# A change to a kernel

A Trainium2 kernel in raw Bass. Each change is traced through the code before it is run; then its result is given, and at the end why.

## The inputs

The reference program's inputs, by name, type and shape:

~~~text
L0_attn_x: float32 [2, 512, 256]
L0_attn_Wq: float32 [3, 256, 256]
L0_attn_Wk: float32 [3, 256, 256]
L0_attn_Wv: float32 [3, 256, 256]
L0_attn_fc_w: float32 [256, 256]
L0_attn_fc_b: float32 [256]
L0_ffn_W_up: float32 [1024, 256]
L0_ffn_W_gate: float32 [1024, 256]
L0_ffn_W_down: float32 [256, 1024]
L1_attn_W_Q: float32 [16, 256, 128]
L1_attn_W_K: float32 [16, 256, 128]
L1_attn_W_V: float32 [16, 256, 128]
L1_attn_W_O: float32 [16, 128, 256]
L1_attn_b_Q: float32 [16, 128]
L1_attn_b_K: float32 [16, 128]
L1_attn_b_V: float32 [16, 128]
L1_attn_b_O: float32 [256]
L1_ffn_weight: float32 [256, 256]
L1_ffn_bias: float32 [256]
~~~

## The kernel

This version passes the check below. Parts that the changes do not touch are left out, as marked.

~~~python
from contextlib import ExitStack
import concourse.bass as bass
from concourse import mybir
F32 = mybir.dt.float32
F32R = mybir.dt.float32r
BF16 = mybir.dt.bfloat16
ALU = mybir.AluOpType
ACT = mybir.ActivationFunctionType
AX = mybir.AxisListType
RADD = bass.bass_isa.ReduceOp.add
P = 128
D = 256
KD = D // P
HALVES = 2
SEQ = 512
CT = SEQ // P
TILES = HALVES * CT
EPS = 1e-5
H0 = 3
DE = 1024
ECH = DE // P
FFN_STEPS = HALVES * ECH
H1 = 16
DH = 128
PAIRS = H1 // 2
WINDOWS = 2 * H1
QSCALE = float(1.0 / (DH ** 0.5))
MASKED = -1e30
W_COLS = KD * 2 * DH
PACK = 4 * W_COLS + 6
QMAX = 127.0
QMIN = -128.0
ROUND = 1.5 * 2.0 ** 23
def build(nc, x, wq0, wk0, wv0, fcT, fcb, wupT, wgateT, wdownT, pack1, bo1, qw, qb, out):
    ctx = ExitStack()
    with ctx:
        def sb(name, shape, dt=F32, where=ctx):
            return where.enter_context(nc.sbuf_tensor(name, shape, dt))
        def sem(name):
            return ctx.enter_context(nc.semaphore(name))
        X = sb("X", [P, TILES, D])
        XN = sb("XN", [P, CT, D])
        XT_hi = sb("XT_hi", [P, KD, HALVES * SEQ], F32R)
        XT_lo = sb("XT_lo", [P, KD, HALVES * SEQ], F32R)
        ident = sb("ident", [P, P])
        ident_b = sb("ident_b", [P, P], BF16)
        ones = sb("ones", [P, P])
        causal = sb("causal", [P, P], BF16)
        neg_half = sb("neg_half", [P, CT])
        fcb_bc = sb("fcb_bc", [P, D])
        bo_bc = sb("bo_bc", [P, D])
        qb_bc = sb("qb_bc", [P, D])
        ws_bc = sb("ws_bc", [P, D])
        wqT = sb("wqT", [P, KD, D], BF16)
        ln_st = sb("ln_st", [P, CT, 6])
        ln_mv = sb("ln_mv", [P, CT, 2])
        ln_ve = sb("ln_ve", [P, CT])
        ln_rs = sb("ln_rs", [P, CT])
        T_up = sb("T_up", [P, KD, DE], F32R)
        T_gate = sb("T_gate", [P, KD, DE], F32R)
        T_down = sb("T_down", [P, ECH, D], F32R)
        w_abs = sb("w_abs", [P, 3])
        w_sum = sb("w_sum", [P, 3])
        tscale = sb("tscale", [P, 3])
        thalf = sb("thalf", [P, 3])
        tnhalf = sb("tnhalf", [P, 3])
# ... lines 67 to 100 left out
        SIL = sb("SIL", [P, 3, SEQ])
        HID = sb("HID", [P, 3, SEQ])
# ... lines 103 to 107 left out
        K_lo = sb("K_lo", [P, 2, SEQ], F32R)
        V_hi = sb("V_hi", [P, TILES, 2 * DH], F32R)
        V_lo = sb("V_lo", [P, TILES, 2 * DH], F32R)
        PR = sb("PR", [P, CT, SEQ])
        PT_hi = sb("PT_hi", [P, CT, SEQ], F32R)
# ... lines 113 to 115 left out
        nmax1 = sb("nmax1", [P, CT])
        sum1 = sb("sum1", [P, CT])
        rec1 = sb("rec1", [P, CT])
        xam = sb("xam", [P, CT])
        xs = sb("xs", [P, CT])
        xinv = sb("xinv", [P, CT])
        XQ1 = sb("XQ1", [P, CT, D])
        XQ2 = sb("XQ2", [P, CT, D])
        XQ_b = sb("XQ_b", [P, CT, D], BF16)
        XQT = sb("XQT", [P, CT, KD, P], BF16)
        Yq = sb("Yq", [P, CT, D])
        OUT = sb("OUT", [P, TILES, D])
        bank = [ctx.enter_context(nc.psum_tensor(f"bank{i}", [P, 512], F32)) for i in range(8)]
        ld_x = [sem(f"ld_x{b}") for b in range(HALVES)]
        ld_qk0, ld_v0, ld_bias, ld_qw = sem("ld_qk0"), sem("ld_v0"), sem("ld_bias"), sem("ld_qw")
        ld_w = [sem(f"ld_w{i}") for i in range(3)]
        ld_pack = sem("ld_pack")
        st_out = sem("st_out")
        pool_step, consts = sem("pool_step"), sem("consts")
        ln_stats, ln_aggr, ln_var = sem("ln_stats"), sem("ln_aggr"), sem("ln_var")
        ln_rstd, ln_norm = sem("ln_rstd"), sem("ln_norm")
        xt_psum, xt_hi, xt_lo = sem("xt_psum"), sem("xt_hi"), sem("xt_lo")
        x_biased, x_added = sem("x_biased"), sem("x_added")
        qw_step, qw_diag = sem("qw_step"), sem("qw_diag")
        pj0_psum, pj0_hi, pj0_done = sem("pj0_psum"), sem("pj0_hi"), sem("pj0_done")
        s0_psum, s0_max, s0_exp = sem("s0_psum"), sem("s0_max"), sem("s0_exp")
        e0_hi, e0_lo, r0 = sem("e0_hi"), sem("e0_lo"), sem("r0")
        o0_psum = sem("o0_psum")
        t_abs, t_sum, t_step, t_neg, t_ready = (sem(n) for n in ("t_abs", "t_sum", "t_step", "t_neg", "t_ready"))
        up_psum, gate_psum, silu_done, prod_done = (sem(n) for n in ("up_psum", "gate_psum", "silu_done", "prod_done"))
        hid_hi, hid_lo, down_done = sem("hid_hi"), sem("hid_lo"), sem("down_done")
        wa_hi, wa_dve, wa_pool = sem("wa_hi"), sem("wa_dve"), sem("wa_pool")
        wb_dve, wb_pool = sem("wb_dve"), sem("wb_pool")
        pj_psum, pj_hi, pj_lo = sem("pj_psum"), sem("pj_hi"), sem("pj_lo")
        s_psum, s_max, s_exp, s_rec, p_norm = (sem(n) for n in ("s_psum", "s_max", "s_exp", "s_rec", "p_norm"))
        t_psum, pt_hi, t_free = sem("t_psum"), sem("pt_hi"), sem("t_free")
        z_psum, z_hi, z_free = sem("z_psum"), sem("z_hi"), sem("z_free")
        o_psum, o_free = sem("o_psum"), sem("o_free")
        q_step, q_ready, qt_psum, qt_done, y_psum, y_scaled, y_done = (
            sem(n) for n in ("q_step", "q_ready", "qt_psum", "qt_done", "y_psum", "y_scaled", "y_done"))
        block = ctx.enter_context(nc.Block())
        LN_BANKS = {0: (0, 1), 1: (6, 7), 2: (0, 1), 3: (0, 1), 4: (0, 1), 5: (4, 5)}
        GF_USES = 2 * H0
        WS_USE, WQT_USE = GF_USES, GF_USES + 1
        def y_use(s, j):
            return GF_USES + 2 + (j if s == 0 else 2 + 6 * (s - 1) + CT + j)
        def v_use(s, m):
            return GF_USES + 4 + 6 * s + m
        def pj0_bank(use):
            return bank[3 + use % 3]
        def q_bank(t):
            return bank[3 * (t % 2)][:].bitcast(BF16)
        def split_mm(pe, dst, a_hi, a_lo, b_hi, b_lo, first, last, share=False):
            pe.matmul(dst, a_hi, b_hi, start=first, stop=False, skip_group_check=share)
            pe.matmul(dst, a_hi, b_lo, start=False, stop=False, skip_group_check=share)
            return pe.matmul(dst, a_lo, b_hi, start=False, stop=last, skip_group_check=share)
        def half_cols(b, c=0, n=CT):
            return slice(b * SEQ + c * P, b * SEQ + (c + n) * P)
        @block.sync
        def _(sp):
            sp.dma_start(X[:, 0:CT, :], x[0].rearrange("(c p) d -> p c d", p=P)).then_inc(ld_x[0], 16)
            sp.dma_start(X[:, CT:TILES, :], x[1].rearrange("(c p) d -> p c d", p=P)).then_inc(ld_x[1], 16)
            sp.dma_start(Wv_sb[:], wv0.rearrange("h (k p) e -> p (h k) e", p=P)).then_inc(ld_v0, 16)
            sp.dma_start(fcT_sb[:], fcT.rearrange("(k p) o -> p k o", p=P)).then_inc(ld_v0, 16)
            for i, w in enumerate((wupT, wgateT)):
                sp.dma_start(wraw[:, i, :].rearrange("p (k e) -> p k e", k=KD),
                             w.rearrange("(k p) e -> p k e", p=P)).then_inc(ld_w[i], 16)
            sp.dma_start(wraw[:, 2, :].rearrange("p (k d) -> p k d", k=ECH),
                         wdownT.rearrange("(k p) d -> p k d", p=P)).then_inc(ld_w[2], 16)
            sp.dma_start(stage[:], pack1[0]).then_inc(ld_pack, 16)
            with sp.Fori(1, PAIRS) as p:
                sp.wait_ge(wb_dve, p)
                sp.wait_ge(wb_pool, p)
                sp.dma_start(stage[:], pack1[p]).then_inc(ld_pack, 16)
            for b in range(HALVES):
                for c in range(CT):
                    t = CT * b + c
                    sp.wait_ge(y_done, t + 1)
                    sp.dma_start(out[b, c * P:(c + 1) * P, :], OUT[:, t, :]).then_inc(st_out, 16)
            sp.wait_ge(st_out, 16 * TILES)
        @block.tensor
        def _(pe):
            def layernorm_turn(k):
                b = k % 2
                b0, b1 = LN_BANKS[k]
                for c in range(CT):
                    pe.wait_ge(ln_norm, CT * k + c + 1)
                    for j, bk in enumerate((b0, b1)):
                        mm = pe.transpose(bank[bk][:, c * P:(c + 1) * P], XN[:, c, j * P:(j + 1) * P], ident[:])
                mm.then_inc(xt_psum, 1)
            pe.wait_ge(consts, 1)
            for g in range(GF_USES):
                h = g % H0
                pe.wait_ge(*((ld_qk0, 32) if g < H0 else (ld_v0, 32)))
                if g >= 3:
                    pe.wait_ge(pj0_done, g - 2)
# ... lines 212 to 235 left out
            def project_y(s):
                b, h = divmod(s, H0)
                pe.wait_ge(xt_lo, 2 * (b + 1))
                for j in range(KD):
                    use = y_use(s, j)
                    pe.wait_ge(pj0_done, use - 2)
                    for k in range(KD):
                        mm = split_mm(pe, pj0_bank(use)[:], GF_hi[:, h, k, j * P:(j + 1) * P],
                                      GF_lo[:, h, k, j * P:(j + 1) * P], XT_hi[:, k, half_cols(b)],
                                      XT_lo[:, k, half_cols(b)], k == 0, k == KD - 1)
                    mm.then_inc(pj0_psum, 1)
            def scores0(s, m):
                b, h = divmod(s, H0)
                i = CT * s + m
                if i >= 3:
                    pe.wait_ge(s0_exp, i - 2)
                for k in range(KD):
                    mm = split_mm(pe, bank[i % 3][:], XT_hi[:, k, half_cols(b, m, 1)], XT_lo[:, k, half_cols(b, m, 1)],
                                  Y_hi[:, k, :], Y_lo[:, k, :], k == 0, k == KD - 1)
                mm.then_inc(s0_psum, 1)
            def values0(s, m):
                b, h = divmod(s, H0)
                use = v_use(s, m)
                pe.wait_ge(pj0_done, use - 2)
                for k in range(KD):
                    mm = split_mm(pe, pj0_bank(use)[:, 0:D], XT_hi[:, k, half_cols(b, m, 1)],
                                  XT_lo[:, k, half_cols(b, m, 1)], GF_hi[:, H0 + h, k, :], GF_lo[:, H0 + h, k, :],
                                  k == 0, k == KD - 1)
                mm.then_inc(pj0_psum, 1)
# ... lines 265 to 307 left out
            def down(q):
                b, e = divmod(q, ECH)
                pe.wait_ge(hid_lo, q + 1)
                if e == 0:
                    pe.wait_ge(x_added, CT * (HALVES + b))
                for c in range(CT):
                    dst = bank[6 + c // 2][:, (c % 2) * D:(c % 2 + 1) * D]
                    pe.matmul(dst, HID_hi[:, q % 3, c * P:(c + 1) * P], T_down[:, e, :],
                              start=(e == 0 and c % 2 == 0), stop=False, skip_group_check=True)
                    mm = pe.matmul(dst, HID_lo[:, q % 3, c * P:(c + 1) * P], T_down[:, e, :],
                                   start=False, stop=(e == ECH - 1), skip_group_check=True)
                mm.then_inc(down_done, 1)
            layernorm_turn(2)
# ... lines 321 to 329 left out
            for q in range(FFN_STEPS - 2, FFN_STEPS):
                down(q)
                if q == FFN_STEPS - 2:
                    layernorm_turn(4)
            def project_qk(w, ww, which):
                b, h = divmod(ww % 4, 2)
                use3 = 3 * ww + which
                pe.wait_ge(pj_lo, 3 * w + which - 1)
                for k in range(KD):
                    cols = slice(h * DH, (h + 1) * DH)
                    mm = split_mm(pe, bank[use3 % 2][:], W_hi[:, which, k, cols], W_lo[:, which, k, cols],
                                  XT_hi[:, k, half_cols(b)], XT_lo[:, k, half_cols(b)], k == 0, k == KD - 1)
                mm.then_inc(pj_psum, 1)
            def project_v(w, ww):
                b, part = divmod(ww % 4, 2)
                use3 = 3 * ww + 2
                pe.wait_ge(pj_lo, 3 * w + 1)
                for i in range(2):
                    c = 2 * part + i
                    for k in range(KD):
                        mm = split_mm(pe, bank[use3 % 2][:, i * 2 * DH:(i + 1) * 2 * DH],
                                      XT_hi[:, k, half_cols(b, c, 1)], XT_lo[:, k, half_cols(b, c, 1)],
                                      W_hi[:, 2, k, :], W_lo[:, 2, k, :], k == 0, k == KD - 1)
                mm.then_inc(pj_psum, 1)
            def scores(w, ww, c):
                slot = ww % 2
                if c == 0:
                    pe.wait_ge(pj_lo, 3 * w + 2)
                if not (isinstance(w, int) and w == 0 and c < 2):
                    pe.wait_ge(s_exp, 4 * w + c - 1)
                n = max((c + 1) * P, 2 * P)
                dst = bank[2 + c % 2]
                cols = slice(c * P, (c + 1) * P)
                pe.matmul(dst[:, 0:n], Q_hi[:, slot, cols], K_hi[:, slot, 0:n], start=True, stop=False)
                pe.matmul(dst[:, cols], ident_b[:], causal[:], start=False, stop=False, skip_group_check=True)
                pe.matmul(dst[:, 0:n], Q_hi[:, slot, cols], K_lo[:, slot, 0:n], start=False, stop=False)
                pe.matmul(dst[:, 0:n], Q_lo[:, slot, cols], K_hi[:, slot, 0:n], start=False,
                          stop=True).then_inc(s_psum, 1)
            def turn(w, c):
                pe.wait_ge(p_norm, 4 * w + c + 1)
                pe.wait_ge(t_free, 4 * w + c + 1)
                for j in range(c + 1):
                    mm = pe.transpose(bank[4 + c % 2][:, j * P:(j + 1) * P], PR[:, c, j * P:(j + 1) * P], ident[:])
                mm.then_inc(t_psum, 1)
            def attend(w, ww, p):
                b, h = divmod(ww, 2)
                pe.wait_ge(t_free, 4 * w + 6)
                pe.wait_ge(z_free, w + 1)
                if h == 0:
                    pe.wait_ge(pj_lo, 12 * p + 6 * (b + 1))
                for j in range(CT):
                    q0 = min(j * P, SEQ - 2 * P)
                    v = (slice(None), CT * b + j, slice(h * DH, (h + 1) * DH))
                    mm = split_mm(pe, bank[6][:, q0:SEQ], V_hi[v], V_lo[v], PT_hi[:, j, q0:SEQ], PT_lo[:, j, q0:SEQ],
                                  j == 0, j == CT - 1, share=True)
                mm.then_inc(z_psum, 1)
            def project_out(p, b):
                pe.wait_ge(wb_dve, p + 1)
                pe.wait_ge(wb_pool, p + 1)
                pe.wait_ge(z_free, 4 * p + 2 * b + 3)
                for r in range(2):
                    pe.wait_ge(o_free, 4 * p + 2 * b + r + 1)
                    for i in range(2):
                        cols = slice((2 * r + i) * P, (2 * r + i + 1) * P)
                        for h in range(2):
                            mm = split_mm(pe, bank[7][:, i * D:(i + 1) * D], Z_hi[:, h, cols], Z_lo[:, h, cols],
                                          WO_hi[:, h, :], WO_lo[:, h, :], h == 0, h == 1)
                    mm.then_inc(o_psum, 1)
            def pair(p, last):
                for ww in range(4):
                    w = 4 * p + ww
                    ahead = not (last and ww >= 2)
                    for c in range(CT):
                        turn(w, c)
                        if not (last and ww == 3):
                            scores(w + 1, ww + 1, c)
                    if ahead:
                        if ww == 2:
                            pe.wait_ge(wa_dve, p + 2)
                            pe.wait_ge(wa_pool, p + 2)
                        project_qk(w + 2, ww + 2, 0)
                    attend(w, ww, p)
                    if ahead:
                        project_qk(w + 2, ww + 2, 1)
                        project_v(w + 2, ww + 2)
                    if ww % 2 == 1:
                        project_out(p, ww // 2)
                    if last and ww == 3:
                        int8_linear(0)
            def int8_linear(b):
                for c in range(CT):
                    t = CT * b + c
                    pe.wait_ge(q_ready, t + 1)
                    if t >= 2:
                        pe.wait_ge(qt_done, t - 1)
                    turned = q_bank(t)
                    for k in range(KD):
                        mm = pe.transpose(turned[:, k * P:(k + 1) * P],
                                          XQ_b[:, c, k * P:(k + 1) * P], ident_b[:])
                    mm.then_inc(qt_psum, 1)
                for c in range(CT):
                    t = CT * b + c
                    pe.wait_ge(qt_done, t + 1)
                    if t >= 2:
                        pe.wait_ge(y_scaled, t - 1)
                    for k in range(KD):
                        mm = pe.matmul(bank[1 + t % 2][:, 0:D], XQT[:, c, k, :], wqT[:, k, :],
                                       start=(k == 0), stop=(k == KD - 1))
                    mm.then_inc(y_psum, 1)
            pe.wait_ge(wa_dve, 1)
            pe.wait_ge(wa_pool, 1)
            pe.wait_ge(xt_lo, 10)
            for w in range(2):
                for which in range(2):
                    use = 3 * w + which
                    if use < 2:
# ... lines 446 to 450 left out
                        mm.then_inc(pj_psum, 1)
                    else:
                        project_qk(w, w, which)
                project_v(w, w)
            pe.wait_ge(gate_psum, FFN_STEPS)
            pe.wait_ge(prod_done, FFN_STEPS)
# ... lines 457 to 460 left out
            with pe.Fori(0, PAIRS - 1) as p:
                pair(p, False)
            pair(PAIRS - 1, True)
            int8_linear(1)
        @block.scalar
        def _(act):
# ... lines 467 to 469 left out
            for dst, row in ((fcb_bc, fcb), (bo_bc, bo1), (qb_bc, qb)):
                act.dma_start(dst[:], row.rearrange("(a d) -> a d", a=1).to_broadcast([P, D])).then_inc(ld_bias, 16)
            def layernorm_hi(k):
                b = k % 2
                act.wait_ge(xt_psum, k + 1)
                for j, bk in enumerate(LN_BANKS[k]):
                    act.copy(XT_hi[:, j, half_cols(b)], bank[bk][:]).then_inc(xt_hi, 1)
            for g in range(GF_USES):
                act.wait_ge(pj0_psum, g + 1)
                act.mul(GF_hi[:, g, :, :].rearrange("p k e -> p (k e)"), pj0_bank(g)[:],
                        1.0 / D ** 0.5 if g < H0 else 1.0 / H0).then_inc(pj0_hi, 1)
            layernorm_hi(0)
            layernorm_hi(1)
            def y_hi(s):
                for j in range(KD):
                    use = y_use(s, j)
                    act.wait_ge(pj0_psum, use + 1)
                    act.copy(Y_hi[:, j, :], pj0_bank(use)[:]).then_inc(pj0_hi, 1)
            y_hi(0)
            for s in range(HALVES * H0):
                def exp0(m):
                    i = CT * s + m
                    act.wait_ge(s0_max, i + 1)
                    if s > 0:
                        act.wait_ge(e0_lo, CT * (s - 1) + m + 1)
                    act.activation(E0[:, m, :], bank[i % 3][:], ACT.Exp, bias=nmax0[:, m:m + 1], scale=1.0,
                                   accum_out=sum0[:, m:m + 1]).then_inc(s0_exp, 1)
                def v_hi(m):
                    use = v_use(s, m)
                    act.wait_ge(pj0_psum, use + 1)
                    act.wait_ge(r0, CT * s + m + 1)
                    act.activation(V0_hi[:, m, :], pj0_bank(use)[:, 0:D], ACT.Copy,
                                   scale=rec0[:, m:m + 1]).then_inc(pj0_hi, 1)
# ... lines 503 to 510 left out
            def silu(q):
                act.wait_ge(up_psum, q + 1)
                if q >= 3:
                    act.wait_ge(prod_done, q - 2)
                act.activation(SIL[:, q % 3, :], bank[2 + q % 2][:], ACT.Silu, scale=tscale[:, 0:1]).then_inc(silu_done, 1)
            def hidden_hi(q):
                act.wait_ge(prod_done, q + 1)
                if q >= 3:
                    act.wait_ge(down_done, q - 2)
                act.copy(HID_hi[:, q % 3, :], HID[:, q % 3, :]).then_inc(hid_hi, 1)
            layernorm_hi(2)
            act.wait_ge(t_step, 2)
# ... lines 523 to 529 left out
            layernorm_hi(4)
            def project_hi(w, ww, which):
                b, h = divmod(ww % 4, 2)
                use3 = 3 * ww + which
                act.wait_ge(pj_psum, 3 * w + which + 1)
                src = bank[use3 % 2][:]
                if which == 2:
                    t0 = CT * b + 2 * h
                    ins = act.copy(V_hi[:, t0:t0 + 2, :].rearrange("p t e -> p (t e)"), src)
                else:
                    dst = (Q_hi, K_hi)[which][:, ww % 2, :]
                    ins = act.activation(dst, src, ACT.Identity, bias=bqk[:, 2 * which + h:2 * which + h + 1], scale=1.0)
                ins.then_inc(pj_hi, 1)
            def exp1(w, c):
                act.wait_ge(s_max, 4 * w + c + 1)
                act.activation(PR[:, c, 0:(c + 1) * P], bank[2 + c % 2][:, 0:(c + 1) * P], ACT.Exp,
                               bias=nmax1[:, c:c + 1], scale=1.0, accum_out=sum1[:, c:c + 1]).then_inc(s_exp, 1)
            def probs_hi(w, c):
                act.wait_ge(t_psum, 4 * w + c + 1)
                act.copy(PT_hi[:, 0:c + 1, c * P:(c + 1) * P],
                         bank[4 + c % 2][:, 0:(c + 1) * P].rearrange("p (j q) -> p j q", q=P)).then_inc(pt_hi, 1)
            def z_high(w, h):
                act.wait_ge(z_psum, w + 1)
                act.activation(Z_hi[:, h, :], bank[6][:], ACT.Identity, bias=bv[:, h:h + 1], scale=1.0).then_inc(z_hi, 1)
            act.wait_ge(wa_dve, 1)
            for w in range(2):
                for which in range(3):
                    project_hi(w, w, which)
            for c in range(CT):
                exp1(0, c)
            layernorm_hi(5)
            act.wait_ge(wb_dve, 1)
            def pair(p, last):
                for ww in range(4):
                    w = 4 * p + ww
                    ahead = not (last and ww >= 2)
                    for c in range(CT):
                        probs_hi(w, c)
                        if not (last and ww == 3):
                            exp1(w + 1, c)
                    if ahead:
                        if ww == 2:
                            act.wait_ge(wa_dve, p + 2)
                        project_hi(w + 2, ww + 2, 0)
                    if ww == 0:
                        act.wait_ge(wb_dve, p + 1)
                    z_high(w, ww % 2)
                    if ahead:
                        project_hi(w + 2, ww + 2, 1)
                        project_hi(w + 2, ww + 2, 2)
            with act.Fori(0, PAIRS - 1) as p:
                pair(p, False)
            pair(PAIRS - 1, True)
            for t in range(TILES):
                act.wait_ge(qt_psum, t + 1)
                c = t % CT
                if t >= CT:
                    act.wait_ge(y_psum, t - CT + 1)
                act.copy(XQT[:, c, :, :].rearrange("p k n -> p (k n)"),
                         q_bank(t)[:, 0:D]).then_inc(qt_done, 1)
        @block.gpsimd
        def _(pool):
            pool.memset(ident[:], 0.0).then_inc(pool_step, 1)
            pool.memset(causal[:], 0.0).then_inc(pool_step, 1)
            pool.memset(ones[:], 1.0).then_inc(pool_step, 1)
            pool.memset(neg_half[:], -0.5).then_inc(pool_step, 1)
            pool.wait_ge(pool_step, 4)
            pool.affine_select(out=ident[:], in_=ident[:], compare_op=ALU.not_equal, fill=1.0, base=0,
                               pattern=[[-1, P]], channel_multiplier=1).then_inc(pool_step, 1)
            pool.affine_select(out=causal[:], in_=causal[:], compare_op=ALU.is_ge, fill=MASKED, base=0,
                               pattern=[[-1, P]], channel_multiplier=1).then_inc(pool_step, 1)
            pool.wait_ge(pool_step, 6)
            pool.tensor_copy(ident_b[:], ident[:]).then_inc(consts, 1)
            def rstd(k):
                pool.wait_ge(ln_var, k + 1)
                pool.tensor_tensor(ln_rs[:], ln_ve[:], neg_half[:], ALU.pow).then_inc(ln_rstd, 1)
            def add_bias(k, bias):
                b = k % 2
                pool.wait_ge(ln_norm, CT * (k + 1))
                for c in range(CT):
                    t = CT * b + c
                    pool.tensor_tensor(X[:, t, :], X[:, t, :], bias[:], ALU.add).then_inc(x_biased, 1)
            rstd(0)
            pool.wait_ge(ld_bias, 48)
            rstd(1)
            add_bias(0, fcb_bc)
            add_bias(1, fcb_bc)
            for s in range(HALVES * H0):
                for m in range(CT):
                    pool.wait_ge(e0_hi, CT * s + m + 1)
                    pool.tensor_tensor(E0_lo[:, m, :], E0[:, m, :], E0_hi[:, m, :], ALU.subtract).then_inc(e0_lo, 1)
                if s == 1:
                    pool.wait_ge(t_abs, 3)
                    nc.gpsimd.partition_all_reduce(w_sum[:], w_abs[:], P, RADD).then_inc(t_sum, 1)
                if s == H0:
                    rstd(2)
            rstd(3)
            def split_a(p):
                pool.wait_ge(wa_hi, 2 * p + 2)
                for i in range(1, 3):
                    last = pool.tensor_tensor(W_lo[:, i, :, :].rearrange("p k e -> p (k e)"),
                                              stage[:, i * W_COLS:(i + 1) * W_COLS],
                                              W_hi[:, i, :, :].rearrange("p k e -> p (k e)"), ALU.subtract)
                last.then_inc(wa_pool, 1)
            def split_b(p):
                pool.wait_ge(wb_dve, p + 1)
                pool.tensor_tensor(WO_lo[:].rearrange("p h o -> p (h o)"), stage[:, 3 * W_COLS:4 * W_COLS],
                                   WO_hi[:].rearrange("p h o -> p (h o)"), ALU.subtract).then_inc(wb_pool, 1)
            split_a(0)
            for q in range(FFN_STEPS):
                pool.wait_ge(hid_hi, q + 1)
                if q >= 3:
                    pool.wait_ge(down_done, q - 2)
                pool.tensor_tensor(HID_lo[:, q % 3, :], HID[:, q % 3, :], HID_hi[:, q % 3, :],
                                   ALU.subtract).then_inc(hid_lo, 1)
                if q == ECH + 1:
# ... lines 646 to 649 left out
            def normalise(w):
                pool.wait_ge(s_rec, w + 1)
                pool.tensor_tensor(PR[:, 0, 0:P], PR[:, 0, 0:P], rec1[:, 0:1].to_broadcast([P, P]),
                                   ALU.mult).then_inc(p_norm, 1)
                for c in range(1, CT):
                    pool.tensor_scalar(PR[:, c, 0:(c + 1) * P], PR[:, c, 0:(c + 1) * P], rec1[:, c:c + 1], 1.0,
                                       ALU.mult, ALU.mult).then_inc(p_norm, 1)
            split_b(0)
            normalise(0)
            def pair(p, last):
                for ww in range(4):
                    if ww == 2 and not last:
                        split_a(p + 1)
                    if not (last and ww == 3):
                        normalise(4 * p + ww + 1)
                    if last and ww == 1:
                        rstd(6)
                        add_bias(6, qb_bc)
                if not last:
                    split_b(p + 1)
# ... lines 670 to 675 left out
        def _(dve):
            def layernorm(k):
                b = k % 2
                tiles = range(CT * b, CT * b + CT)
                for c, t in enumerate(tiles):
                    dve.bn_stats(ln_st[:, c, :], X[:, t, :]).then_inc(ln_stats, 1)
                dve.wait_ge(ln_stats, CT * (k + 1))
                for c in range(CT):
                    dve.bn_aggr(ln_mv[:, c, :], ln_st[:, c, :]).then_inc(ln_aggr, 1)
                dve.wait_ge(ln_aggr, CT * (k + 1))
                dve.tensor_scalar(ln_ve[:], ln_mv[:, :, 1], EPS, None, ALU.add).then_inc(ln_var, 1)
                dve.wait_ge(ln_rstd, k + 1)
                for c, t in enumerate(tiles):
                    dve.tensor_scalar(XN[:, c, :], X[:, t, :], ln_mv[:, c, 0:1], ln_rs[:, c:c + 1],
                                      ALU.subtract, ALU.mult).then_inc(ln_norm, 1)
            def layernorm_lo(k, signal=xt_lo):
                b = k % 2
                for j, bk in enumerate(LN_BANKS[k]):
                    dve.wait_ge(xt_hi, 2 * k + j + 1)
                    dve.tensor_tensor(XT_lo[:, j, half_cols(b)], bank[bk][:], XT_hi[:, j, half_cols(b)],
                                      ALU.subtract).then_inc(signal, 1)
# ... lines 697 to 699 left out
            dve.wait_ge(ld_qw, 16)
            dve.tensor_reduce(qam[:], qw_sb[:], AX.X, ALU.max, apply_absolute_value=True).then_inc(qw_step, 1)
            dve.wait_ge(qw_step, 1)
            dve.tensor_scalar(qws[:], qam[:], 1e-8, 1.0 / QMAX, ALU.max, ALU.mult).then_inc(qw_step, 1)
            dve.wait_ge(qw_step, 2)
            dve.wait_ge(consts, 1)
            dve.reciprocal(qinv[:], qws[:]).then_inc(qw_step, 1)
            for k in range(KD):
                last = dve.tensor_scalar(diag[:, k, :], ident[:], qws[:, k:k + 1], None, ALU.mult)
            last.then_inc(qw_diag, 1)
            dve.wait_ge(qw_step, 3)
            for k in range(KD):
                dve.tensor_scalar(qw_sb[:, k, :], qw_sb[:, k, :], qinv[:, k:k + 1], QMAX, ALU.mult,
                                  ALU.min).then_inc(qw_step, 1)
            dve.wait_ge(qw_step, 5)
            dve.tensor_scalar(qw_sb[:], qw_sb[:], QMIN, ROUND, ALU.max, ALU.add).then_inc(qw_step, 1)
            dve.wait_ge(qw_step, 6)
            dve.tensor_scalar(wq_b[:], qw_sb[:], ROUND, None, ALU.subtract).then_inc(qw_diag, 1)
# ... lines 718 to 734 left out
            def y_low(s):
                for j in range(KD):
                    use = y_use(s, j)
                    acts[0] += 1
                    dve.wait_ge(pj0_hi, acts[0])
                    dve.tensor_tensor(Y_lo[:, j, :], pj0_bank(use)[:], Y_hi[:, j, :],
                                      ALU.subtract).then_inc(pj0_done, 1)
            def max0(s, m):
                i = CT * s + m
                dve.wait_ge(s0_psum, i + 1)
                dve.tensor_reduce(nmax0[:, m:m + 1], bank[i % 3][:], AX.X, ALU.max, negate=True).then_inc(s0_max, 1)
            def after_exp0(s, m):
                i = CT * s + m
                dve.wait_ge(s0_exp, i + 1)
                dve.reciprocal(rec0[:, m:m + 1], sum0[:, m:m + 1]).then_inc(r0, 1)
                dve.tensor_copy(E0_hi[:, m, :], E0[:, m, :]).then_inc(e0_hi, 1)
            def v_low(s, m):
                use = v_use(s, m)
                acts[0] += 1
                dve.wait_ge(pj0_hi, acts[0])
                dve.scalar_tensor_tensor(V0_lo[:, m, :], pj0_bank(use)[:, 0:D], rec0[:, m:m + 1], V0_hi[:, m, :],
                                         ALU.mult, ALU.subtract).then_inc(pj0_done, 1)
            def ternary_abs(i):
                dve.wait_ge(ld_w[i], 16)
                dve.tensor_reduce(w_abs[:, i:i + 1], wraw[:, i, :], AX.X, ALU.add,
                                  apply_absolute_value=True).then_inc(t_abs, 1)
            def ternary_scales():
                dve.wait_ge(t_sum, 1)
                dve.tensor_scalar(tscale[:], w_sum[:], 1.0 / (DE * D), 1e-8, ALU.mult, ALU.add).then_inc(t_step, 1)
                dve.wait_ge(t_step, 1)
                dve.tensor_scalar(thalf[:], tscale[:], 0.5, None, ALU.mult)
                dve.tensor_scalar(tnhalf[:], tscale[:], -0.5, None, ALU.mult)
                dve.tensor_scalar(gdscale[:], tscale[:, 1:2], tscale[:, 2:3], None, ALU.mult).then_inc(t_step, 1)
            def ternary(i, dst):
                dve.wait_ge(t_step, 2)
                if i > 0:
                    dve.wait_ge(t_ready, i)
                dve.tensor_scalar(tneg[:], wraw[:, i, :], tnhalf[:, i:i + 1], None, ALU.is_lt).then_inc(t_neg, 1)
                dve.wait_ge(t_neg, i + 1)
                dve.scalar_tensor_tensor(dst, wraw[:, i, :], thalf[:, i:i + 1], tneg[:], ALU.is_gt,
                                         ALU.subtract).then_inc(t_ready, 1)
            def add_half(b, stage_no, psum_of, scalar=None):
                for c in range(CT):
                    t = CT * b + c
                    dve.wait_ge(x_biased, CT * (b + 1)) if stage_no == 0 else None
                    src = bank[6 + c // 2][:, (c % 2) * D:(c % 2 + 1) * D]
                    if scalar is None:
                        dve.tensor_tensor(X[:, t, :], src, X[:, t, :], ALU.add).then_inc(x_added, 1)
                    else:
                        dve.scalar_tensor_tensor(X[:, t, :], src, scalar, X[:, t, :], ALU.mult,
                                                 ALU.add).then_inc(x_added, 1)
                dve.wait_ge(x_added, CT * (HALVES * stage_no + b + 1))
# ... lines 787 to 815 left out
            def load_a(p):
                dve.wait_ge(ld_pack, 16 * p + 16)
                cols = lambda i: slice(i * W_COLS, (i + 1) * W_COLS)
                flat = lambda t, i: t[:, i, :, :].rearrange("p k e -> p (k e)")
                dve.tensor_scalar(flat(W_hi, 0), stage[:, cols(0)], QSCALE, None, ALU.mult).then_inc(wa_hi, 1)
                dve.tensor_copy(flat(W_hi, 1), stage[:, cols(1)])
                dve.tensor_copy(flat(W_hi, 2), stage[:, cols(2)]).then_inc(wa_hi, 1)
                dve.tensor_scalar(bqk[:, 0:2], stage[:, 4 * W_COLS:4 * W_COLS + 2], QSCALE, None, ALU.mult)
                dve.tensor_copy(bqk[:, 2:4], stage[:, 4 * W_COLS + 2:4 * W_COLS + 4])
                dve.wait_ge(wa_hi, 2 * p + 1)
                dve.scalar_tensor_tensor(flat(W_lo, 0), stage[:, cols(0)], QSCALE, flat(W_hi, 0), ALU.mult,
                                         ALU.subtract).then_inc(wa_dve, 1)
            def load_b(p):
                dve.wait_ge(ld_pack, 16 * p + 16)
                dve.tensor_copy(bv[:], stage[:, 4 * W_COLS + 4:4 * W_COLS + 6])
                dve.tensor_copy(WO_hi[:].rearrange("p h o -> p (h o)"),
                                stage[:, 3 * W_COLS:4 * W_COLS]).then_inc(wb_dve, 1)
# ... lines 833 to 857 left out
            dve.memset(xam[:], 0.0).then_inc(o_free, 1)
            def project_lo(w, ww, which):
                b, h = divmod(ww % 4, 2)
                use3 = 3 * ww + which
                dve.wait_ge(pj_hi, 3 * w + which + 1)
                src = bank[use3 % 2][:]
                if which == 2:
                    t0 = CT * b + 2 * h
                    flat = lambda t: t[:, t0:t0 + 2, :].rearrange("p t e -> p (t e)")
                    ins = dve.tensor_tensor(flat(V_lo), src, flat(V_hi), ALU.subtract)
                else:
                    hi, lo = ((Q_hi, Q_lo), (K_hi, K_lo))[which]
                    ins = dve.scalar_tensor_tensor(lo[:, ww % 2, :], src, bqk[:, 2 * which + h:2 * which + h + 1],
                                                   hi[:, ww % 2, :], ALU.add, ALU.subtract)
                ins.then_inc(pj_lo, 1)
            def max1(w, c):
                dve.wait_ge(s_psum, 4 * w + c + 1)
                dve.tensor_reduce(nmax1[:, c:c + 1], bank[2 + c % 2][:, 0:(c + 1) * P], AX.X, ALU.max,
                                  negate=True).then_inc(s_max, 1)
            def recip1(w):
                dve.wait_ge(s_exp, 4 * w + 4)
                dve.reciprocal(rec1[:], sum1[:]).then_inc(s_rec, 1)
            def probs_lo(w, c):
                dve.wait_ge(pt_hi, 4 * w + c + 1)
                dve.tensor_tensor(PT_lo[:, 0:c + 1, c * P:(c + 1) * P],
                                  bank[4 + c % 2][:, 0:(c + 1) * P].rearrange("p (j q) -> p j q", q=P),
                                  PT_hi[:, 0:c + 1, c * P:(c + 1) * P], ALU.subtract).then_inc(t_free, 1)
            def z_low(w, h):
                dve.wait_ge(z_hi, w + 1)
                dve.scalar_tensor_tensor(Z_lo[:, h, :], bank[6][:], bv[:, h:h + 1], Z_hi[:, h, :], ALU.add,
                                         ALU.subtract).then_inc(z_free, 1)
            def add_out(p, b):
                for r in range(2):
                    dve.wait_ge(o_psum, 4 * p + 2 * b + r + 1)
                    rows = X[:, CT * b + 2 * r:CT * b + 2 * r + 2, :].rearrange("p t d -> p (t d)")
                    dve.tensor_tensor(rows, bank[7][:], rows, ALU.add).then_inc(o_free, 1)
            project_lo(0, 0, 0)
            project_lo(0, 0, 1)
            dve.wait_ge(xt_psum, 5)
            layernorm(5)
            project_lo(0, 0, 2)
            for which in range(3):
                project_lo(1, 1, which)
            for c in range(CT):
                max1(0, c)
            recip1(0)
            load_b(0)
            layernorm_lo(5, t_free)
            dve.wait_ge(x_biased, 2 * TILES)
            def pair(p, last):
                for ww in range(4):
                    w = 4 * p + ww
                    ahead = not (last and ww >= 2)
                    for c in range(CT):
                        probs_lo(w, c)
                        if not (last and ww == 3):
                            max1(w + 1, c)
                    if ahead:
                        project_lo(w + 2, ww + 2, 0)
                    if not (last and ww == 3):
                        recip1(w + 1)
                    z_low(w, ww % 2)
                    if ahead:
                        project_lo(w + 2, ww + 2, 1)
                        project_lo(w + 2, ww + 2, 2)
                    if ww % 2 == 1:
                        add_out(p, ww // 2)
                    if ww == 1 and not last:
                        load_a(p + 1)
                    if last and ww == 1:
                        dve.wait_ge(o_free, 4 * p + 3)
                        layernorm(6)
                        quantise(0)
                if not last:
                    load_b(p + 1)
            def quantise(b):
                n = 5 * b
                if b == 1:
                    dve.wait_ge(y_scaled, CT)
                dve.wait_ge(ln_norm, CT * (7 + b))
                dve.tensor_reduce(xam[:], XN[:], AX.X, ALU.max, apply_absolute_value=True).then_inc(q_step, 1)
                dve.wait_ge(q_step, n + 1)
                dve.tensor_scalar(xs[:], xam[:], 1.0 / QMAX, 1e-12, ALU.mult, ALU.max).then_inc(q_step, 1)
                dve.wait_ge(q_step, n + 2)
                dve.reciprocal(xinv[:], xs[:]).then_inc(q_step, 1)
                dve.wait_ge(q_step, n + 3)
                for c in range(CT):
                    last = dve.tensor_scalar(XQ1[:, c, :], XN[:, c, :], xinv[:, c:c + 1], QMAX, ALU.mult, ALU.min)
                last.then_inc(q_step, 1)
                dve.wait_ge(q_step, n + 4)
                dve.tensor_scalar(XQ2[:], XQ1[:], QMIN, ROUND, ALU.max, ALU.add).then_inc(q_step, 1)
                dve.wait_ge(q_step, n + 5)
                for c in range(CT):
                    if b == 1 and c == 0:
                        dve.wait_ge(qt_psum, CT)
                    dve.tensor_scalar(XQ_b[:, c, :], XQ2[:, c, :], ROUND, None, ALU.subtract).then_inc(q_ready, 1)
            def dequantise(b):
                for c in range(CT):
                    t = CT * b + c
                    dve.wait_ge(y_psum, t + 1)
                    dve.scalar_tensor_tensor(Yq[:, c, :], bank[1 + t % 2][:, 0:D], xs[:, c:c + 1], ws_bc[:],
                                             ALU.mult, ALU.mult).then_inc(y_scaled, 1)
                for c in range(CT):
                    t = CT * b + c
                    dve.wait_ge(y_scaled, t + 1)
                    dve.wait_ge(x_biased, 2 * TILES + t + 1)
                    dve.tensor_tensor(OUT[:, t, :], Yq[:, c, :], X[:, t, :], ALU.add).then_inc(y_done, 1)
            with dve.Fori(0, PAIRS - 1) as p:
                pair(p, False)
            pair(PAIRS - 1, True)
            dequantise(0)
            dve.wait_ge(o_free, 4 * PAIRS + 1)
            layernorm(7)
            quantise(1)
            dequantise(1)
def kernel(**inputs):
    import numpy as np
    import concourse.bacc as bacc
    from concourse.bass_utils import run_bass_kernel_spmd
    def arr(name):
        return np.ascontiguousarray(inputs[name])
    def by_pair(w):
        w = w.reshape(PAIRS, 2, KD, P, DH).transpose(0, 3, 2, 1, 4)
        return w.reshape(PAIRS, P, W_COLS)
    wo = arr("L1_attn_W_O").reshape(PAIRS, 2, DH, D).transpose(0, 2, 1, 3).reshape(PAIRS, P, W_COLS)
    biases = [arr(f"L1_attn_b_{n}").reshape(PAIRS, 2, DH).transpose(0, 2, 1) for n in "QKV"]
    pack = np.concatenate([by_pair(arr(f"L1_attn_W_{n}")) for n in "QKV"] + [wo] + biases, axis=2)
    arrays = {
        "x": arr("L0_attn_x"),
# ... lines 987 to 993 left out
    }
    nc = bacc.Bacc("TRN2", target_bir_lowering=False, num_devices=1)
    aps = [nc.dram_tensor(n, a.shape, mybir.dt.from_np(a.dtype), kind="ExternalInput").ap() for n, a in arrays.items()]
    out = nc.dram_tensor("out", (HALVES, SEQ, D), F32, kind="ExternalOutput").ap()
# ... lines 998 to 1000 left out
~~~

## The check

Each version is built for the chip and then run in the instruction-level simulator with its race detector on. The run must end, and the outputs must be finite and agree with the reference within bounds. A version can fail by a data race, a semaphore race, a deadlock, NaN or inf, wrong values, a read of memory that it has not written, or a refusal by the build. The simulator fills memory that was never written with NaN and refuses most reads of bytes that still belong to an earlier tile.

## Change 1, to the kernel above

~~~diff
--- before.py
+++ after.py
@@ -45,7 +45,9 @@
         ident = sb("ident", [P, P])
         ident_b = sb("ident_b", [P, P], BF16)
         ones = sb("ones", [P, P])
-        causal = sb("causal", [P, P], BF16)
+        ident_r = sb("ident_r", [P, P], F32R)
+        causal = sb("causal", [P, 3 * P], F32R)
+        causal_raw = sb("causal_raw", [P, 3 * P])
         neg_half = sb("neg_half", [P, CT])
         fcb_bc = sb("fcb_bc", [P, D])
         bo_bc = sb("bo_bc", [P, D])
@@ -131,7 +133,7 @@
         ld_w = [sem(f"ld_w{i}") for i in range(3)]
         ld_pack = sem("ld_pack")
         st_out = sem("st_out")
-        pool_step, consts = sem("pool_step"), sem("consts")
+        pool_step, consts, masks = sem("pool_step"), sem("consts"), sem("masks")
         ln_stats, ln_aggr, ln_var = sem("ln_stats"), sem("ln_aggr"), sem("ln_var")
         ln_rstd, ln_norm = sem("ln_rstd"), sem("ln_norm")
         xt_psum, xt_hi, xt_lo = sem("xt_psum"), sem("xt_hi"), sem("xt_lo")
@@ -154,6 +156,14 @@
         q_step, q_ready, qt_psum, qt_done, y_psum, y_scaled, y_done = (
             sem(n) for n in ("q_step", "q_ready", "qt_psum", "qt_done", "y_psum", "y_scaled", "y_done"))
         block = ctx.enter_context(nc.Block())
+        ORDER = [("T", 0), ("T", 1), ("S", 0), ("T", 2), ("S", 1), ("T", 3), ("Q", 0), ("S", 2), ("A", 0),
+                 ("S", 3), ("K", 1), ("V", 2), ("O", 0)]
+        def window_work(ww, last):
+            ahead = not (last and ww >= 2)
+            for kind, c in ORDER:
+                if (kind in "QKV" and not ahead) or (kind == "S" and last and ww == 3) or (kind == "O" and ww % 2 == 0):
+                    continue
+                yield kind, c
         LN_BANKS = {0: (0, 1), 1: (6, 7), 2: (0, 1), 3: (0, 1), 4: (0, 1), 5: (4, 5)}
         GF_USES = 2 * H0
         WS_USE, WQT_USE = GF_USES, GF_USES + 1
@@ -361,7 +371,9 @@
                 dst = bank[2 + c % 2]
                 cols = slice(c * P, (c + 1) * P)
                 pe.matmul(dst[:, 0:n], Q_hi[:, slot, cols], K_hi[:, slot, 0:n], start=True, stop=False)
-                pe.matmul(dst[:, cols], ident_b[:], causal[:], start=False, stop=False, skip_group_check=True)
+                m0 = max(c - 1, 0) * P
+                pe.matmul(dst[:, m0:m0 + 2 * P], ident_r[:], causal[:, P:3 * P] if c == 0 else causal[:, 0:2 * P],
+                          start=False, stop=False, skip_group_check=True)
                 pe.matmul(dst[:, 0:n], Q_hi[:, slot, cols], K_lo[:, slot, 0:n], start=False, stop=False)
                 pe.matmul(dst[:, 0:n], Q_lo[:, slot, cols], K_hi[:, slot, 0:n], start=False,
                           stop=True).then_inc(s_psum, 1)
@@ -398,24 +410,24 @@
             def pair(p, last):
                 for ww in range(4):
                     w = 4 * p + ww
-                    ahead = not (last and ww >= 2)
-                    for c in range(CT):
-                        turn(w, c)
-                        if not (last and ww == 3):
+                    if ww == 2 and not last:
+                        pe.wait_ge(wa_dve, p + 2)
+                        pe.wait_ge(wa_pool, p + 2)
+                    for kind, c in window_work(ww, last):
+                        if kind == "T":
+                            turn(w, c)
+                        elif kind == "S":
                             scores(w + 1, ww + 1, c)
-                    if ahead:
-                        if ww == 2:
-                            pe.wait_ge(wa_dve, p + 2)
-                            pe.wait_ge(wa_pool, p + 2)
-                        project_qk(w + 2, ww + 2, 0)
-                    attend(w, ww, p)
-                    if ahead:
-                        project_qk(w + 2, ww + 2, 1)
-                        project_v(w + 2, ww + 2)
-                    if ww % 2 == 1:
-                        project_out(p, ww // 2)
-                    if last and ww == 3:
-                        int8_linear(0)
+                        elif kind == "A":
+                            if last and ww == 3:
+                                int8_linear(0)
+                            attend(w, ww, p)
+                        elif kind == "V":
+                            project_v(w + 2, ww + 2)
+                        elif kind == "O":
+                            project_out(p, ww // 2)
+                        else:
+                            project_qk(w + 2, ww + 2, c)
             def int8_linear(b):
                 for c in range(CT):
                     t = CT * b + c
@@ -562,44 +574,47 @@
             def pair(p, last):
                 for ww in range(4):
                     w = 4 * p + ww
-                    ahead = not (last and ww >= 2)
-                    for c in range(CT):
-                        probs_hi(w, c)
-                        if not (last and ww == 3):
-                            exp1(w + 1, c)
-                    if ahead:
-                        if ww == 2:
-                            act.wait_ge(wa_dve, p + 2)
-                        project_hi(w + 2, ww + 2, 0)
                     if ww == 0:
                         act.wait_ge(wb_dve, p + 1)
-                    z_high(w, ww % 2)
-                    if ahead:
-                        project_hi(w + 2, ww + 2, 1)
-                        project_hi(w + 2, ww + 2, 2)
+                    if ww == 2 and not last:
+                        act.wait_ge(wa_dve, p + 2)
+                    for kind, c in window_work(ww, last):
+                        if kind == "T":
+                            probs_hi(w, c)
+                        elif kind == "S":
+                            exp1(w + 1, c)
+                        elif kind == "A":
+                            if last and ww == 3:
+                                int8_turned(0)
+                            z_high(w, ww % 2)
+                        elif kind != "O":
+                            project_hi(w + 2, ww + 2, c)
+            def int8_turned(b):
+                for c in range(CT):
+                    t = CT * b + c
+                    act.wait_ge(qt_psum, t + 1)
+                    if b > 0:
+                        act.wait_ge(y_psum, t - CT + 1)
+                    act.copy(XQT[:, c, :, :].rearrange("p k n -> p (k n)"), q_bank(t)[:, 0:D]).then_inc(qt_done, 1)
             with act.Fori(0, PAIRS - 1) as p:
                 pair(p, False)
             pair(PAIRS - 1, True)
-            for t in range(TILES):
-                act.wait_ge(qt_psum, t + 1)
-                c = t % CT
-                if t >= CT:
-                    act.wait_ge(y_psum, t - CT + 1)
-                act.copy(XQT[:, c, :, :].rearrange("p k n -> p (k n)"),
-                         q_bank(t)[:, 0:D]).then_inc(qt_done, 1)
+            int8_turned(1)
         @block.gpsimd
         def _(pool):
             pool.memset(ident[:], 0.0).then_inc(pool_step, 1)
-            pool.memset(causal[:], 0.0).then_inc(pool_step, 1)
+            pool.memset(causal_raw[:], 0.0).then_inc(pool_step, 1)
             pool.memset(ones[:], 1.0).then_inc(pool_step, 1)
             pool.memset(neg_half[:], -0.5).then_inc(pool_step, 1)
             pool.wait_ge(pool_step, 4)
             pool.affine_select(out=ident[:], in_=ident[:], compare_op=ALU.not_equal, fill=1.0, base=0,
                                pattern=[[-1, P]], channel_multiplier=1).then_inc(pool_step, 1)
-            pool.affine_select(out=causal[:], in_=causal[:], compare_op=ALU.is_ge, fill=MASKED, base=0,
-                               pattern=[[-1, P]], channel_multiplier=1).then_inc(pool_step, 1)
+            pool.affine_select(out=causal_raw[:, P:2 * P], in_=causal_raw[:, P:2 * P], compare_op=ALU.is_ge,
+                               fill=MASKED, base=0, pattern=[[-1, P]], channel_multiplier=1).then_inc(pool_step, 1)
             pool.wait_ge(pool_step, 6)
             pool.tensor_copy(ident_b[:], ident[:]).then_inc(consts, 1)
+            pool.tensor_copy(ident_r[:], ident[:]).then_inc(masks, 1)
+            pool.tensor_copy(causal[:], causal_raw[:]).then_inc(masks, 1)
             def rstd(k):
                 pool.wait_ge(ln_var, k + 1)
                 pool.tensor_tensor(ln_rs[:], ln_ve[:], neg_half[:], ALU.pow).then_inc(ln_rstd, 1)
@@ -907,21 +922,21 @@
             def pair(p, last):
                 for ww in range(4):
                     w = 4 * p + ww
-                    ahead = not (last and ww >= 2)
-                    for c in range(CT):
-                        probs_lo(w, c)
-                        if not (last and ww == 3):
+                    for kind, c in window_work(ww, last):
+                        if kind == "T":
+                            probs_lo(w, c)
+                        elif kind == "S":
                             max1(w + 1, c)
-                    if ahead:
-                        project_lo(w + 2, ww + 2, 0)
-                    if not (last and ww == 3):
-                        recip1(w + 1)
-                    z_low(w, ww % 2)
-                    if ahead:
-                        project_lo(w + 2, ww + 2, 1)
-                        project_lo(w + 2, ww + 2, 2)
-                    if ww % 2 == 1:
-                        add_out(p, ww // 2)
+                        elif kind == "A":
+                            if last and ww == 3:
+                                dequantise(0)
+                            z_low(w, ww % 2)
+                        elif kind == "O":
+                            add_out(p, ww // 2)
+                        else:
+                            project_lo(w + 2, ww + 2, c)
+                        if (kind == "K" or (last and ww == 2 and kind == "S" and c == CT - 1)):
+                            recip1(w + 1)
                     if ww == 1 and not last:
                         load_a(p + 1)
                     if last and ww == 1:
@@ -965,7 +980,6 @@
             with dve.Fori(0, PAIRS - 1) as p:
                 pair(p, False)
             pair(PAIRS - 1, True)
-            dequantise(0)
             dve.wait_ge(o_free, 4 * PAIRS + 1)
             layernorm(7)
             quantise(1)
~~~

### Trace

**Step 1. Inventory.**
- Buffers: `ident_r` [128,128] F32R is new. `causal` becomes [128,384] F32R, and `causal_raw` [128,384] F32 is new. Semaphore `masks` is new.
- `ORDER`/`window_work`: one shared order T0 T1 S0 T2 S1 T3 Q S2 A S3 K V O.
- PE `scores`: the mask matmul is now 256 columns wide, in banks 2/3.
- PE `pair`: new order. The `wa_*` waits move to the start of ww 2, and `int8_linear(0)` (banks 0,3,1,2) moves before the last `attend`.
- ACT `pair`: same order, `wb_dve`/`wa_dve` waits earlier, `int8_turned(0)` before the last `z_high`.
- Pool: builds `causal_raw`, then makes two copies incrementing `masks`.
- DVE `pair`: same order, `recip1` after K, `dequantise(0)` at the last A.

**Step 2. Space and operands.** Growth is 512 + 1280 + 1536 = 3328 bytes per partition. The total cannot be formed, since buffer declarations are left out. Both mask operands are F32R in SBUF, written by Pool `tensor_copy` from F32. Output is fp32 PSUM.

**Step 3. Mask values.** c=0: m0=0, n=256, `causal[:, P:3*P]` = [triangle, zeros]. c=1: m0=0, n=256, [zeros, triangle]. c=2: columns 128:384, n=384. c=3: columns 256:512, n=512. The triangle always lands on block c, inside 0:n, and within the region the `start=True` matmul has written. Identity transposed times mask gives the mask, and zeros add nothing. -1e30 stays finite under F32R. The arithmetic holds.

**Step 4. Who orders the mask writes before PE reads them?** No printed or added line waits on `masks`, and the semaphore did not exist before, so no unchanged hidden line can wait on it. PE's `consts` wait covers Pool's work only up to `ident_b`, which is issued ahead of both new copies. Is there another edge? PE executes `pe.wait_ge(wa_pool, 1)` before the window-0 projections, and scores of window 0 need their Q and K. `wa_pool` 1 comes from the end of `split_a(0)`, far behind the copies on Pool. The Trainium skill's GPSIMD page says consecutive Pool instructions are no barrier between cores, but each core starts N+1 only after its share of N, and completion needs all eight cores. So completion of `split_a(0)` implies each core finished its share of the `ident_r` and `causal` copies, writes drained. The data is ordered by `wa_pool`; `masks` is merely unused. Within Pool, `wait_ge(pool_step, 4)` and then 6 cover the memset, the select and the copies' sources.

**Step 5. Can exp overwrite `PR` before it is turned?** `exp1(w+1,c)` needs `s_max`, which needs `s_psum` from S_c. T_c precedes S_c for every c: T0/S0, T1/S1, T2/S2, T3/S3. The matmuls complete in program order (TensorE page), so the reads are over. Pool's in-place normalise of window w is covered by `p_norm` in `turn`.

**Step 6. PSUM reuse.** Middle window w=5: T2 needs `t_free` 23. With two seeds from `layernorm_lo(5, t_free)`, that is 21 `probs_lo`, so (5,0) is done and bank 4 is free. S2 of window 6 needs `s_exp` 25, which is exp(6,0), so bank 2 is free; ACT issued that at S0. S3 needs 26, exp(6,1). Q of window 7 needs `pj_lo` 20, K 21, V 22: each is the use two back, on alternating banks 0/1. At the wrap, ww+2=5 ends with use 17 (bank 1) and the next pair starts with use 6 (bank 0), so alternation survives.

**Step 7. Q, K, V, PT, Z slots.** Q(w+2) overwrites the slot of window w, whose scores ended in the preceding window. S2/S3 of w+1 use the other slot. V(w+2) follows A(w): at ww 2 it replaces tiles 0,1, last read by A at ww 1. `attend` at ww 2 needs `pj_lo` 12p+12, satisfied by the V issued at ww 1. PT of w+1 waits for T0(w+1), behind A(w). Z_hi/Z_lo for the next even window wait on `z_psum`, behind O.

**Step 8. Is there a cycle in the loop?** DVE `recip1(w+1)` follows K and waits `s_exp` 4w+8. ACT's S3 comes before its K, so it is reached. `normalise(w+1)` then feeds T0(w+1). In the last pair, ww 0 and 1 have K; ww 2 lacks it and the S3 clause fires; ww 3 needs none. `recip1` runs exactly once per window.

**Step 9. Earlier weight waits.** At ww 2 PE waits `wa_dve`/`wa_pool` p+2 before T0. DVE issues `load_a(p+1)` after O of ww 1, which PE has already issued. Pool does `normalise(4p+2)` at ww 1 and then `split_a(p+1)`, neither needing T0 of ww 2. The stage DMA needs `wb_*` p+1, raised before pair p. ACT's `wb_dve` p+1 is also raised before DVE enters pair p. No cycle. `load_a` overwrites W and `bqk` only after DVE consumed V of ww 1, so PE and ACT are done with them.

**Step 10. Last pair, p=7, ww 3.** Work is T0–T3, A, O. `q_ready` 1..4 comes from `quantise(0)` after ww 1. Transposes t=0..3 use banks 0,3,0,3. Bank 0's projections were drained by the `pj_lo` 96 wait at ww 2. Bank 3's scores were drained because T3 needed `p_norm`, hence `s_rec` and all exps. Products use banks 1,2, equally drained. t=2 transposes wait `qt_done` 1; products t=2 wait `y_scaled` 1. ACT is at `int8_turned(0)` and DVE at `dequantise(0)`, both before their z work, matching PE. All three progress.

**Step 11. Does `dequantise(0)` read finished X?** It touches half 0 only. `add_out(7,0)` ended before `layernorm(6)`, and `x_biased` 17..20 waits for Pool's `add_bias(6)`, issued at ww 1. `add_out(7,1)` changes half 1. `xs` is rewritten only after `y_scaled` 4. For half 1, t=4 waits `qt_done` 3 and `y_scaled` 3, and ACT waits `y_psum` 1 before replacing XQT slot 0. Those guards remain.

**Step 12. Weighing.** No fault follows from the traced lines. The riskiest new access is PE reading `causal`/`ident_r` without waiting on `masks`; `pe.wait_ge(wa_pool, 1)` closes it through Pool's per-core order. Residual risk is the unformable space total and how strictly that indirect edge is judged. The forecast is a pass.

Verdict before the run: it passes the check (chance of passing: 86 in 100).

### Result

The version passed the check.

## Why change 1 passed

A near version deadlocked:

~~~text
DeadlockException: Deadlock detected!
simulate(): machine quiescent with 26 timeline(s) still parked — deadlock:
  core 0 I-2099: parked on SemWait { wait: SyncWait { sync_type: semaphore, id: 172, ant_name: Some("qt_done"), wait_mode: sem_ge_imm, wait_value: Some(1), wait_reg: None }, receive_overhead_ns: 29 }
  core 0 I-2788: parked on SemWait { wait: SyncWait { sync_type: semaphore, id: 164, ant_name: Some("z_psum"), wait_mode: sem_ge_imm, wait_value: Some(32), wait_reg: None }, receive_overhead_ns: 8 }
[cut]
~~~

From that version to this one:

~~~diff
--- before.py
+++ after.py
@@ -585,17 +585,20 @@
                             exp1(w + 1, c)
                         elif kind == "A":
+                            if last and ww == 3:
+                                int8_turned(0)
                             z_high(w, ww % 2)
                         elif kind != "O":
                             project_hi(w + 2, ww + 2, c)
+            def int8_turned(b):
+                for c in range(CT):
+                    t = CT * b + c
+                    act.wait_ge(qt_psum, t + 1)
+                    if b > 0:
+                        act.wait_ge(y_psum, t - CT + 1)
+                    act.copy(XQT[:, c, :, :].rearrange("p k n -> p (k n)"), q_bank(t)[:, 0:D]).then_inc(qt_done, 1)
             with act.Fori(0, PAIRS - 1) as p:
                 pair(p, False)
             pair(PAIRS - 1, True)
-            for t in range(TILES):
-                act.wait_ge(qt_psum, t + 1)
-                c = t % CT
-                if t >= CT:
-                    act.wait_ge(y_psum, t - CT + 1)
-                act.copy(XQT[:, c, :, :].rearrange("p k n -> p (k n)"),
-                         q_bank(t)[:, 0:D]).then_inc(qt_done, 1)
+            int8_turned(1)
         @block.gpsimd
         def _(pool):
@@ -926,4 +929,6 @@
                             max1(w + 1, c)
                         elif kind == "A":
+                            if last and ww == 3:
+                                dequantise(0)
                             z_low(w, ww % 2)
                         elif kind == "O":
@@ -976,5 +981,4 @@
                 pair(p, False)
             pair(PAIRS - 1, True)
-            dequantise(0)
             dve.wait_ge(o_free, 4 * PAIRS + 1)
             layernorm(7)
~~~

The easiest place to break is the last window, w = 31, where tensor now runs `int8_linear(0)` before `attend`. Its transposes of the third tile (t = 2) reuse bank 0 after `pe.wait_ge(qt_done, t - 1)`, that is `qt_done` ≥ 1. Only scalar's `act.copy(XQT...)` raises that.

In the near version those copies stood after `pair(PAIRS - 1, True)`, behind `z_high(31)`, which waits for `z_psum` ≥ 32. Only the `attend` behind tensor's int8 block raises that. The message shows both ends: I-2099 parked on `qt_done` 1 and I-2788 on `z_psum` 32. It names no engines; the code assigns them to tensor and scalar.

Here `int8_turned(0)` precedes `z_high`, so `qt_done` reaches 4 without `z_psum`. The products form a second loop: t = 2 waits for `y_scaled` ≥ 1, from `dequantise(0)`. Behind `z_low(31)`, that would wait on `z_hi`, hence again on `attend`. Placing it before `z_low` avoids this; not run with only the scalar half moved.

The rule comes from the code: in-order streams must not each place the wait before the increment the other needs.

The new mask has no wait on `masks`; tensor's `wa_pool` ≥ 1 follows those copies on the Pool stream, and all cores must finish `split_a(0)`.

The trace in hindsight. Step 10 decided it: it places the scalar and vector int8 work "both before their z work, matching PE", exactly what the near version lacked. Recounted: 23 - 2 = 21 `probs_lo` in step 6; 12 · 7 + 12 = 96 in step 10; `o_free` 1 + 28 + 2 = 31 behind step 11; 512 + 1280 + 1536 = 3328 bytes in step 2. Step 12 ranks the mask read as riskiest, while the near run shows the int8 order as a real break point. The pass settles the space doubt and that the checker accepts the indirect mask ordering; for the chip that ordering rests on the GPSIMD page. Step 4 rests partly on left-out lines, where window 0's first scores are likely issued.

To carry over. When a block moves ahead of another on one engine's stream, list each wait inside it and check that the engine raising that semaphore does so before its own wait on the work that was moved behind.
